# A change to a kernel

A Trainium2 kernel in raw Bass. Each change is traced through the code before it is run; then its result is given, and at the end why.

## The inputs

The reference program's inputs, by name, type and shape:

~~~text
x: float32 [1250, 1024]
src: int32 [21250]
dst: int32 [21250]
edge_weight: float32 [21250]
L0_gnn_bias: float32 [1024]
L0_ffn_router_w: float32 [8, 1024]
L0_ffn_w1: float32 [8, 512, 1024]
L0_ffn_b1: float32 [8, 512]
L0_ffn_w2: float32 [8, 1024, 512]
L0_ffn_b2: float32 [8, 1024]
~~~

## The kernel

This version passes the check below. Parts that the changes do not touch are left out, as marked.

~~~python
from contextlib import ExitStack
import concourse.bass as bass
from concourse import mybir
ALU = mybir.AluOpType
ACT = mybir.ActivationFunctionType
AX = mybir.AxisListType
F32 = mybir.dt.float32
F16 = mybir.dt.float16
I32 = mybir.dt.int32
U32 = mybir.dt.uint32
P = 128
N = 1250
D = 1024
KB = D // P
NE = 21250
E = 8
F = 512
FB = F // P
HALF = 512
EPS = 1e-5
SCALE = 64.0
TILES = (N + P - 1) // P
LAST = N - P
REPEAT = P * TILES - N
WIN = 64
WINS = D // WIN
GRP = 4
LEAST = 3
CHUNKS = (NE + P - 1) // P
NCH = 172
FAR = 2 ** 20
BIG = 512.0
CAP = N // P * P + 2 * P
DUMP = E * CAP
TILES_MAX = (2 * N + E * (P - 1)) // P
TMAX = 32
UNITS = 8
RING = UNITS // 2
MAGIC = 0x5F3759DF
H_ID, H_TRI, H_ONE, H_ONE2, H_IOTA, H_END = 0, 128, 256, 384, 512, 512 + D
S_ID, S_I64, S_I16, S_I8, S_CH, S_EB, S_MASK, S_DUMP, S_IT, S_SC, S_END = (
    0, 128, 192, 208, 216, 220, 228, 238, 258, 290, 291)
class Chain:
    def __init__(self, eng, sem, per):
        self.eng, self.sem, self.per, self.base, self.n = eng, sem, per, 0, 0
    def start(self, index):
        assert self.n in (0, self.per), (self.n, self.per)
        self.base, self.n = index * self.per, 0
    def inc(self, ins):
        self.n += 1
        ins.then_inc(self.sem, 1)
    def link(self, ins):
        self.inc(ins)
        self.eng.wait_ge(self.sem, self.base + self.n)
    def link_apart(self, ins, passed):
        self.link(ins)
        self.eng.sem_inc(passed, 1)
def build_program(nc, x, src, dst, edge_w, bias, router, w1u, w2u, b1, b2, c16, c32, ci, cl, out):
    ctx = ExitStack()
    with ctx:
        def sb(name, shape, dt):
            return ctx.enter_context(nc.sbuf_tensor(name, shape, dt))
        def sem(name):
            return ctx.enter_context(nc.semaphore(name))
        lists = nc.dram_tensor("lists", [DUMP + 4 * P, 4], I32).ap()
        rows = nc.dram_tensor("rows", [N, D], I32).ap()
        acc = nc.dram_tensor("acc", [N + P, D], F32).ap()
        k16 = sb("k16", [P, H_END], F16)
        k32 = sb("k32", [P, S_END], F32)
        kdest = sb("kdest", [P, 4 * TILES], I32)
        slots = sb("slots", [P, 2, 2, UNITS, D], F16)
        wT = slots[:, 1]
        dst1h = slots[:, 0].rearrange("p a b c -> p (a b c)")[:, 0:NCH * WIN].rearrange("p (c n) -> p c n", n=WIN)
        late = sb("late", [P, NCH * 2 * WIN], F16)
        stat = late[:].rearrange("p (c n) -> p c n", n=2 * WIN)
        BCOLS = E * (F + D)
        brow = late[:, 0:BCOLS]
        xs = late[:, BCOLS:BCOLS + 2 * D]
        staging = sb("staging", [P, UNITS, D], F32)
        rows16 = staging[:, RING:UNITS, :].rearrange("p r n -> p (r n)").bitcast(F16).rearrange(
            "p (a h n) -> p a h n", a=2, h=2)
        ring1h = sb("ring1h", [P, 2 * GRP, D], F16)
        x1 = ring1h[:].rearrange("p r n -> p (r n)").bitcast(F32)[:, 0:2 * D].rearrange("p (r n) -> p r n", n=D)
        spare = ring1h[:, GRP:2 * GRP, :].rearrange("p r n -> p (r n)").bitcast(F32)
        quant = spare[:, 0:8 * P].rearrange("p (h q n) -> p h q n", h=2, q=4)
        b12 = spare[0:12, 0:D].bitcast(F16).rearrange("p (a n) -> p a n", a=2)
        tt = spare[0:1, D:D + 2 * TMAX * E].rearrange("p (a i e) -> p a i e", a=2, e=E)
        xin = sb("xin", [P, 2, D], F32)
        xb = sb("xb", [P, 2, D], F32)
# ... lines 90 to 95 left out
        wsum = xln2[:]
        row1 = rows16[:, 0]
        row2 = rows16[:, 1]
        xTs = sb("xTs", [P, 3, 2, KB, P], F16)
        xT = xTs[:, 0:2]
        x2T = xTs[:, 2]
        srcw_flat = xTs[:].rearrange("p a b c d -> p (a b c d)").bitcast(F32)[:, 0:WINS * NCH]
# ... lines 103 to 121 left out
        brow12 = row2[0:12, 0, :].bitcast(F32)
        rw = sb("rw", [P, KB, E], F32)
        rws = sb("rws", [P, KB, 2 * E], F16)
        bn6 = sb("bn6", [P, 2, 2, 6], F32)
        mv = sb("mv", [P, 2, 2], F32)
# ... lines 127 to 148 left out
        ents = sb("ents", [P, 8, 4], I32)
        gidx = sb("gidx", [P, 1], I32)
        dest_i = sb("dest_i", [P, 1], I32)
        psA = ctx.enter_context(nc.psum_tensor("psA", [P, 2, HALF], F32))
        psT = ctx.enter_context(nc.psum_tensor("psT", [P, 2, KB, P], F16))
        psW = ctx.enter_context(nc.psum_tensor("psW", [P, 4, HALF], F32))
        psG = (psA[:].rearrange("p a n -> p (a n)"), psW[:, 2:4, :].rearrange("p a n -> p (a n)"))
        psR = psW[:, 0]
        psK = psW[:, 1]
        psH = psW[:, 2]
        psHT = psW[:, 3].bitcast(F16).rearrange("p (s f n) -> p s f n", s=2, f=FB)
        s = {}
        for name in """k32_in consts_in edges_in biases_in brow_in bcast_in pads_set brow_zero quant_done edges_turned
                       parts_done dst1h_done wtab_done range_turned range_done range_row stat_hi_done stat_lo_done
                       win_merged dve_passed pool_passed act_passed brought wsplit_done xln_done hi1_done lo1_done xb_done t1_done t1_copied
                       gnn_done x1_done stats_done xln2_done hi2_done lo2_done t2_done t2_copied router_done
                       nb_done exp_done gate_done mask_done rank_done slot_done count_done table_done rws_done
                       lists_set b12_lo mcum_zero wsplit_hi gidx_done
                       lo_done hi_done ents_in xs_in xs_done l1_done gelu_done hhi_done hlo_done ht_done ht_copied l2_done
                       y_done dest_done y_added out_done
                       xsT_copied c_edge c_rng c_ln c_rt c_rk c_tab c_row""".split():
            s[name] = sem(name)
        S = s
        src1h_ready = [sem(f"src1h_ready{g}") for g in range(GRP)]
        src1h_used = [sem(f"src1h_used{g}") for g in range(GRP)]
        x_in = [sem(f"x_in{h}") for h in range(2)]
        x1_out = [sem(f"x1_out{h}") for h in range(2)]
        row_out = [sem(f"row_out{h}") for h in range(2)]
        listed = [sem(f"listed{h}") for h in range(2)]
        unit_in = [sem(f"unit_in{r}") for r in range(UNITS)]
        ident = k16[:, H_ID:H_ID + P]
        tri = k16[:, H_TRI:H_TRI + P]
        ones = k16[:, H_ONE:H_ONE + P]
        ones2 = k16[:, H_ONE2:H_ONE2 + P]
        iota1 = k16[:, H_IOTA:H_IOTA + D]
        scale_col = k32[:, S_SC:S_SC + 1]
        ident32 = k32[:, S_ID:S_ID + P]
        def tile_start(t):
            return P * t - REPEAT * (t // (TILES - 1))
        def tiles(body, eng):
            body(0, 0)
            body(1, 1)
            with eng.Fori(1, TILES // 2 - 1) as i:
                body(2 * i, 0)
                body(2 * i + 1, 1)
            for t in range(TILES - 2, TILES + 2):
                body(t, t % 2)
        def within(v, low, high):
            return v if isinstance(v, int) else v.with_bounds(min_val=low, max_val=high)
        def known(t, low):
            return t >= low if isinstance(t, int) else True
        def below(t, high):
            return t < high if isinstance(t, int) else True
        def stats_for(eng, w, stat_group):
            both = eng.value_load(wpack[0:1, 1, bass.ds(w, 1)], min_val=0, max_val=2 ** 12)
            begin, end = within(both >> 6, 0, NCH // GRP), within(both & 63, 0, NCH // GRP)
            with eng.If(end > begin):
                with eng.Fori(begin, end) as g:
                    stat_group(within(g, 0, NCH // GRP - 1))
        def window_range(eng, w):
            v = eng.value_load(wpack[0:1, 0, bass.ds(w, 1)], min_val=2, max_val=2 ** 24)
            return (within((v >> 6) & 255, 0, NCH - LEAST * GRP), within(v & 63, LEAST, NCH // GRP),
                    within(v >> 14, 0, WINS * NCH // GRP))
        block = ctx.enter_context(nc.Block())
        @block.sync
        def _(sp):
            full = NE // P - P
            rest = NE - (P + full) * P
            sp.dma_start(k32[:], c32).then_inc(S["k32_in"], 16)
            for j, a in enumerate((src, dst)):
                sp.dma_start(edge_i[:, 0, j, :], a[0:P * P].rearrange("(c e) -> c e", e=P)).then_inc(S["edges_in"], 16)
            sp.dma_start(edge_f[:, 0, :], edge_w[0:P * P].rearrange("(c e) -> c e", e=P)).then_inc(S["edges_in"], 16)
            sp.wait_ge(S["pads_set"], 1)
            for j, a in enumerate((src, dst)):
                sp.dma_start(edge_i[0:full, 1, j, :],
                             a[P * P:(P + full) * P].rearrange("(c e) -> c e", e=P)).then_inc(S["edges_in"], 16)
                sp.dma_start(edge_i[full:full + 1, 1, j, 0:rest],
                             a[(P + full) * P:NE].rearrange("(c e) -> c e", c=1)).then_inc(S["edges_in"], 16)
            sp.dma_start(edge_f[0:full, 1, :],
                         edge_w[P * P:(P + full) * P].rearrange("(c e) -> c e", e=P)).then_inc(S["edges_in"], 16)
            sp.dma_start(edge_f[full:full + 1, 1, 0:rest],
                         edge_w[(P + full) * P:NE].rearrange("(c e) -> c e", c=1)).then_inc(S["edges_in"], 16)
            sp.dma_start(k16[:], c16).then_inc(S["consts_in"], 16)
            sp.dma_start(kdest[:], ci).then_inc(S["consts_in"], 16)
            sp.dma_start(rw[:], router).then_inc(S["biases_in"], 16)
            sp.dma_start(brow12[0:4, :], b1).then_inc(S["biases_in"], 16)
            sp.dma_start(brow12[4:12, :], b2).then_inc(S["biases_in"], 16)
            for r in range(RING):
                sp.dma_start(staging[:, r, :], w1u[r, :, :]).then_inc(unit_in[r], 16)
            sp.dma_start(lists, cl).then_inc(S["lists_set"], 16)
            def load_x(t):
                sp.wait_ge(S["xb_done"], t - 1)
                sp.wait_ge(S["xln_done"], t - 1)
                sp.dma_start(xin[:, t % 2, :], x[bass.ds(tile_start(t), P), :]).then_inc(x_in[t % 2], 16)
            def load_unit(e, u, place):
                w = w1u if u < 4 else w2u
                sp.dma_start(staging[:, place, :], w[bass.ds(4 * e + u % 4, 1), :, :].rearrange("a p n -> (a p) n")
                             ).then_inc(unit_in[place], 16)
            load_x(2)
            for t in range(TILES + 1):
# ... lines 249 to 255 left out
                if u == TILES - 1:
                    sp.wait_ge(x1_out[1 - u % 2], 16 * (TILES // 2))
                    sp.wait_ge(row_out[1 - u % 2], 16 * (TILES // 2))
                if u >= 0:
                    sp.wait_ge(S["x1_done"], u + 1)
                    sp.dma_start(acc[bass.ds(tile_start(u), P), :], x1[:, u % 2, :]).then_inc(x1_out[u % 2], 16)
                if t + 3 < TILES:
                    load_x(t + 3)
                if u >= 0:
                    sp.wait_ge(S["lo2_done"], u + 1)
                    sp.dma_start(rows[bass.ds(tile_start(u), P), :], row2[:, u % 2, :].bitcast(I32)
                                 ).then_inc(row_out[u % 2], 16)
            sp.wait_ge(S["brow_zero"], 1)
            sp.wait_ge(S["b12_lo"], 1)
            for j in range(2):
                sp.dma_start(brow[32 * j:32 * j + 1, :].rearrange("o (r n) -> o r n", n=D), b12[:, j, :]
                             ).then_inc(S["brow_in"], 16)
            sp.wait_ge(S["t2_done"], TILES)
            for h in range(2):
                sp.wait_ge(row_out[h], 16 * (TILES // 2))
            sp.wait_ge(S["xs_in"], 16)
            for u in range(RING, UNITS):
                load_unit(1, u, u)
            with sp.Fori(2, E) as e:
                for u in range(UNITS):
                    sp.wait_ge(S["lo_done"], UNITS * (e - 1) + u + 1)
                    load_unit(e, u, u)
            tiles_used = sp.value_load(fmisc[0:1, 1, E - 1:E], min_val=E, max_val=TILES_MAX)
# ... lines 284 to 287 left out
        def _(pool):
            pool.memset(edge_i[:, 1], FAR)
            pool.memset(edge_f[:, 1, :], 0.0).then_inc(S["pads_set"], 1)
            pool.memset(ent[:], 0).then_inc(S["mcum_zero"], 1)
            pool.memset(mcum[:, 0, :], 0.0).then_inc(S["mcum_zero"], 1)
            def stat_group(g):
                shape = [P, GRP, WIN]
                pool.tensor_tensor(stat[:, bass.ds(GRP * g, GRP), WIN:2 * WIN], dst1h[:, bass.ds(GRP * g, GRP), :],
                                   whl[:, 1, bass.ds(GRP * g, GRP)].unsqueeze(2).to_broadcast(shape), ALU.mult
                                   ).then_inc(S["stat_lo_done"], GRP)
            def merge(j):
                pool.wait_ge(S["brought"], 2 * j + 2)
                if not isinstance(j, int) or j > 0:
                    pool.wait_ge(S["wsplit_done"], j)
                pool.tensor_tensor(wsum, whigh, wlow, ALU.add).then_inc(S["win_merged"], 1)
            def split_low(j):
                pool.wait_ge(S["wsplit_hi"], j + 1)
                hi = wT[:, 0, bass.ds(j, 1), :].rearrange("p a n -> p (a n)")
                lo = wT[:, 1, bass.ds(j, 1), :].rearrange("p a n -> p (a n)")
                pool.tensor_tensor(lo, wsum, hi, ALU.subtract).then_inc(S["wsplit_done"], 1)
            def low1(t, h):
                pool.wait_ge(S["hi1_done"], t + 1)
                pool.tensor_tensor(row1[:, h, D:2 * D], xln[:], row1[:, h, 0:D], ALU.subtract
                                   ).then_inc(S["lo1_done"], 1)
            def bias_sum(t, h):
                pool.wait_ge(x_in[h], 16 * (t // 2 + 1))
                if known(t, 2):
                    pool.wait_ge(S["x1_done"], t - 1)
                pool.tensor_tensor(xb[:, h, :], xin[:, h, :], biasb[:], ALU.add).then_inc(S["xb_done"], 1)
            pool.wait_ge(S["bcast_in"], 16)
            bias_sum(0, 0)
            low1(0, 0)
# ... lines 320 to 333 left out
                split_low(j)
            def scatter(t, h):
                pool.wait_ge(S["slot_done"], t + 1)
                pool.wait_ge(S["gate_done"], t + 1)
                pool.sem_inc(S["pool_passed"], 1)
                for c in range(2):
                    pool.indirect_dma_start(
                        lists, bass.IndirectOffsetOnAxis(ap=slot_i[:, h, c:c + 1], axis=0), ent[:, h, c, :], None
                    ).then_inc(listed[h], 16)
            def gnn_tile(t, h):
                if below(t, TILES - 1):
                    bias_sum(t + 1, 1 - h)
                if isinstance(t, int) and t == 1:
                    pool.wait_ge(S["gnn_done"], 1)
                    pool.memset(brow, 0.0).then_inc(S["brow_zero"], 1)
                if known(t, 1) and below(t, TILES + 1):
                    low2(t - 1, 1 - h)
                if below(t, TILES - 2):
                    low1(t + 2, h)
                if known(t, 2):
                    scatter(t - 2, h)
            def low2(t, h):
                pool.wait_ge(S["hi2_done"], t + 1)
                pool.tensor_tensor(row2[:, h, D:2 * D], xln2[:], row2[:, h, 0:D], ALU.subtract
                                   ).then_inc(S["lo2_done"], 1)
            pool.wait_ge(S["lists_set"], 16)
            tiles(gnn_tile, pool)
            def gather(i):
                pool.wait_ge(S["ents_in"], 16 * (i + 1))
                if not (isinstance(i, int) and i == 0):
                    pool.wait_ge(S["xs_done"], i)
                    pool.wait_ge(S["xs_in"], 16 * i)
                pool.tensor_copy(gidx[:], ents[:, bass.ds(i & 7, 1), 0:1].rearrange("p a n -> p (a n)")
                                 ).then_inc(S["gidx_done"], 1)
                pool.wait_ge(S["gidx_done"], i + 1)
                pool.sem_inc(S["pool_passed"], 1)
                pool.indirect_dma_start(xs.bitcast(I32), None, rows, bass.IndirectOffsetOnAxis(ap=gidx[:, 0:1], axis=0)
                                        ).then_inc(S["xs_in"], 16)
            for h in range(2):
# ... lines 373 to 380 left out
            def add_rows(i):
                pool.wait_ge(S["y_added"], 16 * i)
                pool.tensor_copy(dest_i[:], ents[:, bass.ds(i & 7, 1), 1:2].rearrange("p a n -> p (a n)")
                                 ).then_inc(S["dest_done"], 1)
                pool.wait_ge(S["dest_done"], i + 1)
                pool.wait_ge(S["y_done"], i + 1)
                pool.sem_inc(S["pool_passed"], 1)
                pool.indirect_dma_start(acc, bass.IndirectOffsetOnAxis(ap=dest_i[:, 0:1], axis=0), yout, None,
                                        compute_op=ALU.add).then_inc(S["y_added"], 16)
# ... lines 390 to 394 left out
        def _(act):
            def norm1(t, h, scales):
                if known(t, 1):
                    act.wait_ge(S["lo1_done"], t)
                act.activation(xln[:], xin[:, h, :], ACT.Identity, bias=scales[:, 1:2], scale=scales[:, 0:1]
                               ).then_inc(S["xln_done"], 1)
                act.wait_ge(S["xln_done"], t + 1)
                if known(t, 2):
                    act.wait_ge(S["t1_done"], t - 1)
                act.copy(row1[:, h, 0:D], xln[:]).then_inc(S["hi1_done"], 1)
            for h in range(2):
                act.dma_start(xin[:, h, :], x[h * P:(h + 1) * P, :]).then_inc(x_in[h], 16)
            act.dma_start(biasb[:], bias.to_broadcast([P, D])).then_inc(S["bcast_in"], 16)
            act.wait_ge(S["stats_done"], 1)
            norm1(0, 0, ab0[:, 0])
# ... lines 410 to 413 left out
            def stat_group(g):
                one4, to4 = dst1h[:, bass.ds(GRP * g, GRP), :], stat[:, bass.ds(GRP * g, GRP), :]
                w4 = whl[:, 0, bass.ds(GRP * g, GRP)]
                for k in range(GRP):
                    ins = act.activation(to4[:, k, 0:WIN], one4[:, k, :], ACT.Copy, scale=w4[:, k:k + 1])
                ins.then_inc(S["stat_hi_done"], GRP)
            def bring(w, h):
                _, groups, before = window_range(act, w)
                act.wait_ge(src1h_used[GRP - 1], before + groups + 2)
                if h == 0 and not (isinstance(w, int) and w == 0):
                    act.wait_ge(S["win_merged"], w // 2)
                here = slice(WIN * h, WIN * h + WIN)
                act.copy(whigh[here], psW[0:WIN, 2 * h:2 * h + 2, :].rearrange("p a n -> p (a n)"))
                act.copy(wlow[here], psW[WIN:2 * WIN, 2 * h:2 * h + 2, :].rearrange("p a n -> p (a n)")
                         ).then_inc(S["brought"], 1)
            def split_high(j):
                act.wait_ge(S["win_merged"], j + 1)
                act.copy(wT[:, 0, bass.ds(j, 1), :].rearrange("p a n -> p (a n)"), wsum).then_inc(S["wsplit_hi"], 1)
# ... lines 432 to 446 left out
            def norm2(t, h, scales):
                if known(t, 1):
                    act.wait_ge(S["lo2_done"], t)
                act.activation(xln2[:], x1[:, h, :], ACT.Identity, bias=scales[:, 1:2], scale=scales[:, 0:1]
                               ).then_inc(S["xln2_done"], 1)
                act.wait_ge(S["xln2_done"], t + 1)
                if known(t, 2):
                    act.wait_ge(row_out[h], 16 * (t // 2))
                act.copy(row2[:, h, 0:D], xln2[:]).then_inc(S["hi2_done"], 1)
            def copy_t2(t):
                act.wait_ge(S["t2_done"], t + 1)
                if known(t, 1):
                    act.wait_ge(S["router_done"], t)
                act.copy(x2T, psT[:]).then_inc(S["t2_copied"], 1)
            def gnn_tile(t, h):
                if known(t, 2) and below(t, TILES):
                    high_unit(t - 2)
                if known(t, 2):
                    copy_t2(t - 2)
                if below(t, TILES + 1):
                    act.wait_ge(S["stats_done"], t + 2)
                if known(t, 1) and below(t, TILES + 1):
                    norm2(t - 1, 1 - h, ab[:, h, :, 1])
                if known(t, 2):
                    act.wait_ge(S["nb_done"], t - 1)
                    if known(t, 3):
                        act.wait_ge(S["gate_done"], t - 2)
                    act.activation(ex[:], m8[:, 1:2], ACT.Exp, bias=nb[:], scale=1.0 / SCALE).then_inc(S["exp_done"], 1)
                if below(t, TILES - 2):
                    norm1(t + 2, h, ab[:, h, :, 0])
            def high_unit(u):
                r = u % RING
                act.wait_ge(unit_in[r], 16 * (u // RING + 1))
                act.activation(slots[:, 0, 0, u, :], staging[:, r, :], ACT.Copy, scale=SCALE).then_inc(S["hi_done"], 1)
# ... lines 481 to 484 left out
            def load_entries(i):
                row = 0 if isinstance(i, int) and i == 0 else act.value_load(
                    ftab[0:1, 1, i:i + 1] if isinstance(i, int) else ftab[0:1, 1, bass.ds(i, 1)], min_val=0,
                    max_val=DUMP + 3 * P)
                if not (isinstance(i, int) and i == 0):
                    act.wait_ge(S["ents_in"], 16 * i)
                act.dma_start(ents[:, bass.ds(i & 7, 1), :].rearrange("p a n -> p (a n)"), lists[bass.ds(row, P), :]
                              ).then_inc(S["ents_in"], 16)
# ... lines 493 to 497 left out
            def gelu(i):
                act.wait_ge(S["l1_done"], i + 1)
                act.activation(hgelu, psH, ACT.Gelu, scale=1.0 / SCALE).then_inc(S["gelu_done"], 1)
                act.wait_ge(S["gelu_done"], i + 1)
                act.copy(hsplit[:, 0, :], hgelu).then_inc(S["hhi_done"], 1)
            def gated(i):
                act.wait_ge(S["l2_done"], i + 1)
                if not (isinstance(i, int) and i == 0):
                    act.wait_ge(S["y_added"], 16 * i)
                act.activation(yout, psA[:].rearrange("p a n -> p (a n)"), ACT.Copy,
                               scale=ents[:, bass.ds(i & 7, 1), 2:3].rearrange("p a n -> p (a n)").bitcast(F32)
                               ).then_inc(S["y_done"], 1)
            def next_weights(i, units):
                fresh = act.value_load(ftab[0:1, 2, bass.ds(i, 1)], min_val=0, max_val=1)
                e = act.value_load(ftab[0:1, 0, bass.ds(i, 1)], min_val=0, max_val=E - 1)
                with act.If(fresh * (E - 1 - e) > 0):
                    for u in units:
                        act.wait_ge(unit_in[u], 16 * e + (48 if u < RING else 16))
                        to = slots[:, bass.ds((e + 1) & 1, 1), 0, u, :].rearrange("p a n -> p (a n)")
                        act.activation(to, staging[:, u, :], ACT.Copy, scale=SCALE).then_inc(S["hi_done"], 1)
# ... lines 518 to 528 left out
        def _(dve):
# ... lines 530 to 535 left out
            def bn(src_tile, kind):
                for b in range(2):
                    c_ln.inc(dve.bn_stats(bn6[:, kind, b, :], src_tile[:, b * HALF:(b + 1) * HALF]))
# ... lines 539 to 564 left out
            L = c_edge.link
            dve.wait_ge(S["edges_in"], 16 * 9)
            dve.wait_ge(S["k32_in"], 16)
            c_edge.start(0)
            L(dve.tensor_scalar(tmp_i, edge_i[:, :, 1, :], 6, None, ALU.arith_shift_right))
# ... lines 570 to 573 left out
            L(dve.tensor_scalar(quant[:, :, 3, :], edge_f, SCALE, None, ALU.mult))
            dve.engine_nop().then_inc(S["quant_done"], 1)
            R = c_rng.link
            c_rng.start(0)
# ... lines 578 to 587 left out
            dve.engine_nop().then_inc(S["range_done"], 1)
            dve.wait_ge(S["edges_turned"], 1)
            L(dve.tensor_copy(eT, psA[:].rearrange("p a n -> p (a n)").rearrange("p (q n) -> p q n", q=4)))
            L(dve.tensor_copy(whi16[:], eT[:, 3, :]))
# ... lines 592 to 598 left out
            filled = [0]
            def R(ins):
                c_rng.inc(ins)
                w = filled[0]
                if w < WINS:
                    c_edge.inc(dve.scalar_tensor_tensor(srcw[:, w, :], eT[:, 0, 0:NCH], float(w), eT[:, 2, 0:NCH],
                                                        ALU.is_equal, ALU.mult))
                    filled[0] += 1
                dve.wait_ge(S["c_rng"], c_rng.base + c_rng.n)
            dve.wait_ge(S["range_turned"], 1)
            R(dve.tensor_reduce(lohiT[:], psT[0:2 * WINS, 0].rearrange("p a n -> p (a n)").bitcast(F32)[:, 0:P], AX.X, ALU.max))
            dve.engine_nop().then_inc(S["range_row"], 1)
            dve.wait_ge(S["range_turned"], 2)
            R(dve.tensor_copy(wrow[:, 0:2, :].rearrange("p a w -> p (a w)"),
                              psT[0:1, 1].rearrange("p a n -> p (a n)").bitcast(F32)[:, 0:2 * WINS]))
            R(dve.scalar_tensor_tensor(wrow[:, 2, :], wrow[:, 0, :], -1.0, wrow[:, 1, :], ALU.mult, ALU.min))
            R(dve.tensor_scalar(wrow[:, 2, :], wrow[:, 2, :], float(NCH - LEAST * GRP), None, ALU.min))
# ... lines 616 to 637 left out
            dve.wait_ge(S["c_edge"], c_edge.base + c_edge.n)
            dve.wait_ge(S["consts_in"], 32)
            def onehots(g, w, c):
                hot4 = ring1h[:, bass.ds(GRP * (g & 1), GRP), :]
                src4 = srcw_flat[:, bass.ds(w * NCH + c, GRP)]
                for k in range(GRP):
                    dve.wait_ge(src1h_used[k], g + 1)
                    dve.tensor_scalar(hot4[:, k, :], iota1, src4[:, k:k + 1], None, ALU.is_equal
                                      ).then_inc(src1h_ready[k], 1)
            def window(w):
                first, groups, before = window_range(dve, w)
                for j in range(LEAST):
                    onehots(before + j, w, within(first + GRP * j, 0, NCH - GRP))
                with dve.If(groups > LEAST):
                    with dve.Fori(LEAST, groups) as j:
                        onehots(before + j, w, within(first + GRP * j, 0, NCH - GRP))
            with dve.Fori(0, WINS // 2) as i:
                window(2 * i)
                window(2 * i + 1)
            dve.wait_ge(S["brought"], WINS)
            dve.wait_ge(S["biases_in"], 48)
            c_tab.start(0)
            T_ = c_tab.link
            T_(dve.tensor_scalar(rws[:, :, 0:E], rw[:], SCALE, None, ALU.mult))
            T_(dve.scalar_tensor_tensor(rws[:, :, E:2 * E], rw[:], SCALE, rws[:, :, 0:E], ALU.mult, ALU.subtract))
            T_(dve.tensor_scalar(b12[:, 0, :], brow12[:], SCALE, None, ALU.mult))
            T_(dve.scalar_tensor_tensor(b12[:, 1, :], brow12[:], SCALE, b12[:, 0, :], ALU.mult, ALU.subtract))
            dve.engine_nop().then_inc(S["rws_done"], 1)
            dve.engine_nop().then_inc(S["b12_lo"], 1)
            def copy_t1(t, h):
                dve.wait_ge(S["t1_done"], t + 1)
                if known(t, 2):
                    dve.wait_ge(S["gnn_done"], t - 1)
                dve.tensor_copy(xT[:, h], psT[:]).then_inc(S["t1_copied"], 1)
            def rank_slots(t, h):
                dve.wait_ge(S["rank_done"], t + 1)
                if known(t, 2):
                    dve.wait_ge(listed[h], 32 * (t // 2))
                c_rk.start(t)
                c_rk.link(dve.tensor_tensor(pos[:, 0, :], psK[:, 0:E], k32[:, S_EB:S_EB + E], ALU.add))
                c_rk.inc(dve.tensor_tensor(pos[:, 1, :], pos[:, 0, :], pick[:, 0, :], ALU.mult))
                c_rk.link(dve.tensor_tensor(pos[:, 2, :], pos[:, 0, :], pick[:, 1, :], ALU.mult))
                c_rk.link(dve.tensor_reduce(slotf[:], pos[:, 1:3, :], AX.X, ALU.add))
                dve.tensor_tensor(slot_i[:, h, :], slotf[:], dump_cols(t), ALU.add).then_inc(S["slot_done"], 1)
            def dump_cols(t):
                return k32[:, bass.ds(2 * t + S_DUMP, 2)]
            def mask_col(t):
                return k32[:, bass.ds(t + S_MASK, 1)]
            def entry_cols(t):
                return kdest[:, bass.ds(4 * t, 4)].rearrange("p (c a) -> p c a", a=2)
            def route(t, h):
                dve.wait_ge(S["router_done"], t + 1)
                c_rt.start(t)
                K = c_rt.link
# ... lines 692 to 712 left out
            def low_unit(t):
                dve.wait_ge(S["hi_done"], t - 1)
                u = t - 2
                hi = slots[:, 0, 0, bass.ds(u, 1), :].rearrange("p a n -> p (a n)")
                lo = slots[:, 0, 1, bass.ds(u, 1), :].rearrange("p a n -> p (a n)")
                st = staging[:, bass.ds(u % RING, 1), :].rearrange("p a n -> p (a n)")
                dve.scalar_tensor_tensor(lo, st, SCALE, hi, ALU.mult, ALU.subtract).then_inc(S["lo_done"], 1)
            def residual(t, h):
                dve.wait_ge(S["gnn_done"], t + 1)
                dve.wait_ge(S["xb_done"], t + 1)
                if known(t, 2):
                    dve.wait_ge(x1_out[h], 16 * (t // 2))
                    dve.wait_ge(S["xln2_done"], t - 1)
                dve.scalar_tensor_tensor(x1[:, h, :], psG[h], 1.0 / SCALE, xb[:, h, :],
                                         ALU.mult, ALU.add).then_inc(S["x1_done"], 1)
            def gnn_tile(t, h):
                one, two = below(t, TILES - 2), known(t, 1) and below(t, TILES + 1)
                if two:
                    residual(t - 1, 1 - h)
                if one or two:
                    c_ln.start(t + 1)
                if one:
                    dve.wait_ge(x_in[h], 16 * (t // 2 + 2))
                    bn(xin[:, h, :], 0)
                if two:
                    dve.wait_ge(S["x1_done"], t)
                    bn(x1[:, 1 - h, :], 1)
                if known(t, 2):
                    dve.wait_ge(S["xln_done"], t if below(t, TILES) and not isinstance(t, int) else min(t, TILES))
                    dve.wait_ge(S["xln2_done"], t - 2 if below(t, TILES + 2) and not isinstance(t, int) else t - 2)
                if one or two:
                    first = 0 if one else 1
                    kinds = 2 if one and two else 1
                    scales(first, kinds, ab[:, h, 0, first:first + kinds], ab[:, h, 1, first:first + kinds])
                if known(t, 2) and below(t, TILES):
                    low_unit(t)
                if known(t, 2):
                    route(t - 2, h)
                if below(t, TILES - 1):
                    copy_t1(t + 1, 1 - h)
                if known(t, 2):
                    rank_slots(t - 2, h)
            dve.wait_ge(S["mcum_zero"], 2)
            copy_t1(0, 0)
            tiles(gnn_tile, dve)
            dve.wait_ge(S["count_done"], 1)
            T_(dve.tensor_copy(cnts[:, 0, :], psR[0:1, 0:E]))
            T_(dve.tensor_scalar(cnts[:, 1, :], cnts[:, 0, :], float(P - 1), None, ALU.add))
            T_(dve.tensor_copy(cnti[:, 0, :], cnts[:, 1, :]))
            T_(dve.tensor_scalar(cnti[:, 0, :], cnti[:, 0, :], 7, None, ALU.arith_shift_right))
            T_(dve.tensor_scalar(cnts[:, 2, :], cnti[:, 0, :], 1.0, None, ALU.max))
            T_(dve.memset(cnts[:, 3, :], 1.0))
            T_(dve.tensor_tensor_scan(cnts[:, 4, :], cnts[:, 3, :], cnts[:, 2, :], 0.0, ALU.mult, ALU.add))
            T_(dve.tensor_copy(fmisc[:, 1, :], cnts[:, 4, :]))
            T_(dve.tensor_scalar(fmisc[:, 2, :], cnts[:, 4, :], -1.0, None, ALU.add))
            T_(dve.tensor_tensor(fmisc[:, 0, :], cnts[:, 0, :], k32[0:1, S_EB:S_EB + E], ALU.add))
# ... lines 769 to 782 left out
            def copy_rows(i):
                dve.wait_ge(S["xs_done"], i + 1)
                dve.tensor_copy(xsT, psT[:]).then_inc(S["xsT_copied"], 1)
            def split_h(i):
                dve.wait_ge(S["hhi_done"], i + 1)
                dve.tensor_tensor(hsplit[:, 1, :], hgelu, hsplit[:, 0, :], ALU.subtract).then_inc(S["hlo_done"], 1)
            def copy_h(i):
                dve.wait_ge(S["ht_done"], i + 1)
                dve.tensor_copy(hT[:, :, 0:FB, :], psHT).then_inc(S["ht_copied"], 1)
# ... lines 792 to 795 left out
            def next_weights(i, units):
                fresh = dve.value_load(ftab[0:1, 2, bass.ds(i, 1)], min_val=0, max_val=1)
                e = dve.value_load(ftab[0:1, 0, bass.ds(i, 1)], min_val=0, max_val=E - 1)
                with dve.If(fresh * (E - 1 - e) > 0):
                    for u in units:
                        dve.wait_ge(S["hi_done"], UNITS * (e + 1) + u + 1)
                        base = slots[:, bass.ds((e + 1) & 1, 1), :, u, :].rearrange("p a s n -> p (a s) n")
                        dve.scalar_tensor_tensor(base[:, 1, :], staging[:, u, :], SCALE, base[:, 0, :],
                                                 ALU.mult, ALU.subtract).then_inc(S["lo_done"], 1)
# ... lines 805 to 811 left out
        def _(pe):
            pe.wait_ge(S["quant_done"], 1)
            turned = psA[:].rearrange("p a n -> p (a n)").rearrange("p (q h n) -> p q h n", q=4, h=2)
            for q in range(4):
                for h in range(2):
                    ins = pe.transpose(turned[:, q, h, :], quant[:, h, q, :], ident32)
            ins.then_inc(S["edges_turned"], 1)
            pe.wait_ge(S["range_done"], 1)
            pe.transpose(psT[0:2 * WINS, 0].rearrange("p a n -> p (a n)").bitcast(F32)[:, 0:P], lohi[:], ident32
                         ).then_inc(S["range_turned"], 1)
            pe.wait_ge(S["range_row"], 1)
            pe.transpose(psT[0:1, 1].rearrange("p a n -> p (a n)").bitcast(F32)[:, 0:2 * WINS], lohiT[:],
                         ident32[0:2 * WINS, 0:2 * WINS]).then_inc(S["range_turned"], 1)
            for k in range(GRP):
                pe.sem_inc(src1h_used[k], 2)
            pe.wait_ge(S["wtab_done"], 1)
            def group(g, c, h, start):
                st4 = stat[:, bass.ds(c, GRP), :]
                hot4 = ring1h[:, bass.ds(GRP * (g & 1), GRP), :]
                pe.wait_ge(S["stat_hi_done"], c + GRP)
                pe.wait_ge(S["stat_lo_done"], c + GRP)
                for k in range(GRP):
                    pe.wait_ge(src1h_ready[k], g + 1)
                    st, hot = st4[:, k, :], hot4[:, k, :]
                    for b in range(2):
                        ins = pe.matmul(psW[:, 2 * h + b, :], st, hot[:, b * HALF:(b + 1) * HALF],
                                        start=(start and k == 0), stop=False, skip_group_check=True)
                    ins.then_inc(src1h_used[k], 1)
            def window(w, h):
                first, groups, before = window_range(pe, w)
                if not isinstance(w, int):
                    pe.wait_ge(S["brought"], w - 1)
                for j in range(LEAST):
                    group(before + j, within(first + GRP * j, 0, NCH - GRP), h, j == 0)
                with pe.If(groups > LEAST):
                    with pe.Fori(LEAST, groups) as j:
                        group(before + j, within(first + GRP * j, 0, NCH - GRP), h, False)
            window(0, 0)
            window(1, 1)
            with pe.Fori(1, WINS // 2) as i:
                window(2 * i, 0)
                window(2 * i + 1, 1)
            def turn(rows, out_t, done):
                for part in range(2):
                    for k in range(KB):
                        ins = pe.transpose(out_t[:, part, k, :], rows[:, part * D + k * P:part * D + (k + 1) * P], ident)
                ins.then_inc(done, 1)
            def turn1(t, h):
                pe.wait_ge(S["lo1_done"], t + 1)
                if known(t, 1):
                    pe.wait_ge(S["t1_copied"], t)
                if known(t, 3):
                    pe.wait_ge(S["t2_copied"], t - 2)
                turn(row1[:, h, :], psT, S["t1_done"])
            def rank(t, h):
                pe.wait_ge(S["mask_done"], t + 1)
                if known(t, 1):
                    pe.wait_ge(S["slot_done"], t)
                pe.matmul(psK[:, 0:E], tri, mk[:, 0, :], start=True, stop=False)
                pe.matmul(psK[:, 0:E], ones, mcum[:, h, :], start=False, stop=True).then_inc(S["rank_done"], 1)
            def turn2(t, h):
                pe.wait_ge(S["lo2_done"], t + 1)
                pe.wait_ge(S["t1_copied"], t + 3 if below(t, TILES - 2) and not isinstance(t, int) else min(t + 3, TILES))
                if known(t, 1):
                    pe.wait_ge(S["t2_copied"], t)
                turn(row2[:, h, :], psT, S["t2_done"])
            def router_mm(t):
                pe.wait_ge(S["t2_copied"], t + 1)
                if known(t, 1):
                    pe.wait_ge(S["mask_done"], t)
                for part in range(2):
                    for k in range(KB):
                        ins = pe.matmul(psR[:, 0:2 * E], x2T[:, part, k, :], rws[:, k, :],
                                        start=(part == 0 and k == 0), stop=(part == 1 and k == KB - 1))
                ins.then_inc(S["router_done"], 1)
            def products(t, h, blocks):
                for k in blocks:
                    for part, wpart in ((0, 0), (0, 1), (1, 0)):
                        for b in range(2):
                            ins = pe.matmul(psG[h][:, b * HALF:(b + 1) * HALF], xT[:, h, part, k, :],
                                            wT[:, wpart, k, b * HALF:(b + 1) * HALF],
                                            start=(k == 0 and part == 0 and wpart == 0), stop=(k == KB - 1 and part == 1))
                if blocks[-1] == KB - 1:
                    ins.then_inc(S["gnn_done"], 1)
            def gnn_tile(t, h):
                now = below(t, TILES)
                if now:
                    pe.wait_ge(S["t1_copied"], t + 1)
                    if known(t, 2):
                        pe.wait_ge(S["x1_done"], t - 1)
                    products(t, h, (0, 1))
                if known(t, 2):
                    turn2(t - 2, h)
                if now:
                    products(t, h, (2, 3))
                if known(t, 2):
                    router_mm(t - 2)
                if below(t, TILES - 1):
                    turn1(t + 1, 1 - h)
                if now:
                    products(t, h, (4, 5))
                if known(t, 2):
                    rank(t - 2, h)
                if now:
                    products(t, h, (6, 7))
            pe.wait_ge(S["wsplit_done"], WINS // 2)
            pe.wait_ge(S["rws_done"], 1)
            turn1(0, 0)
            tiles(gnn_tile, pe)
            pe.wait_ge(S["mask_done"], TILES)
            pe.matmul(psR[:, 0:E], ones, mcum[:, 0, :], start=True, stop=True).then_inc(S["count_done"], 1)
            pe.wait_ge(S["table_done"], 1)
            pe.wait_ge(S["brow_in"], 32)
            last = pe.value_load(fmisc[0:1, 2, E - 1:E], min_val=E - 1, max_val=TILES_MAX - 1)
            def turn_rows(i):
                pe.wait_ge(S["xs_in"], 16 * (i + 1))
                if not (isinstance(i, int) and i == 0):
                    pe.wait_ge(S["xsT_copied"], i)
                turn(xs, psT, S["xs_done"])
            def layer1(i, e):
                pe.wait_ge(S["xsT_copied"], i + 1)
                if not (isinstance(i, int) and i == 0):
                    pe.wait_ge(S["gelu_done"], i)
                pe.wait_ge(S["lo_done"], UNITS * e + RING)
                slot = slots[:, bass.ds(e & 1, 1)].rearrange("p o a b n -> p (o a) b n")
                pe.matmul(psH, ones2, brow[:, bass.ds(e * F, F)], start=True, stop=False)
                for k in range(KB):
                    cols = slice((k % 2) * F, (k % 2) * F + F)
                    for part, wpart in ((0, 0), (0, 1), (1, 0)):
                        ins = pe.matmul(psH, xsT[:, part, k, :], slot[:, wpart, k // 2, cols],
                                        start=False, stop=(k == KB - 1 and part == 1))
                ins.then_inc(S["l1_done"], 1)
            def turn_h(i):
                pe.wait_ge(S["hlo_done"], i + 1)
                if not (isinstance(i, int) and i == 0):
                    pe.wait_ge(S["ht_copied"], i)
                for part in range(2):
                    for f in range(FB):
                        ins = pe.transpose(psHT[:, part, f, :], hsplit[:, part, f * P:(f + 1) * P], ident)
                ins.then_inc(S["ht_done"], 1)
            def layer2(i, e):
                pe.wait_ge(S["ht_copied"], i + 1)
                if not (isinstance(i, int) and i == 0):
                    pe.wait_ge(S["y_done"], i)
                pe.wait_ge(S["lo_done"], UNITS * e + UNITS)
                slot = slots[:, bass.ds(e & 1, 1)].rearrange("p o a b n -> p (o a) b n")
                for b in range(2):
                    pe.matmul(psA[:, b, :], ones2, brow[:, bass.ds(E * F + e * D + b * HALF, HALF)], start=True, stop=False)
                for f in range(FB):
                    for part, wpart in ((0, 0), (0, 1), (1, 0)):
                        for b in range(2):
                            ins = pe.matmul(psA[:, b, :], hT[:, part, f, :], slot[:, wpart, 4 + f, b * HALF:(b + 1) * HALF],
                                            start=False, stop=(f == FB - 1 and part == 1))
                ins.then_inc(S["l2_done"], 1)
            turn_rows(0)
            layer1(0, 0)
# ... lines 968 to 971 left out
                e1 = pe.value_load(ftab[0:1, 0, bass.ds(i + 1, 1)], min_val=0, max_val=E - 1)
                layer1(i + 1, e1)
                turn_rows(i + 2)
                layer2(i, e0)
                turn_h(i + 1)
            layer2(last, E - 1)
def constants(np):
    p = np.arange(P)
    k16 = np.zeros((P, H_END), np.float16)
    k16[:, H_ID:H_ID + P] = np.eye(P)
    k16[:, H_TRI:H_TRI + P] = p[:, None] < p[None, :]
    k16[:, H_ONE:H_ONE + P] = 1
    k16[0, H_ONE2:H_ONE2 + P] = 1
    k16[32, H_ONE2:H_ONE2 + P] = 1
    k16[:, H_IOTA:H_IOTA + D] = np.arange(1, D + 1)
    k32 = np.zeros((P, S_END), np.float32)
    k32[:, S_ID:S_ID + P] = np.eye(P)
    k32[:, S_I64:S_I64 + WIN] = np.arange(WIN)
    k32[:, S_I16:S_I16 + WINS] = np.arange(WINS)
    k32[:, S_I8:S_I8 + E] = np.arange(E)
    for h in range(2):
        k32[:, S_CH + h] = BIG - (p + P * h)
        k32[:, S_CH + 2 + h] = p + P * h + 1
    k32[:, S_EB:S_EB + E] = np.arange(E) * CAP
    k32[:, S_MASK:S_MASK + TILES] = 1
    k32[:REPEAT, S_MASK + TILES - 1] = 0
# ... lines 998 to 1006 left out
    pads[:, 1] = N + np.arange(DUMP + 4 * P) % P
    return k16, k32, kd, pads
def kernel(x, src, dst, edge_weight, L0_gnn_bias, L0_ffn_router_w, L0_ffn_w1, L0_ffn_b1, L0_ffn_w2, L0_ffn_b2):
    import numpy as np
    import concourse.bacc as bacc
    from concourse.bass_utils import run_bass_kernel_spmd
    def lay(a):
        return np.ascontiguousarray(a)
    k16, k32, kd, pads = constants(np)
    w1 = np.asarray(L0_ffn_w1).transpose(0, 2, 1).reshape(E, UNITS // 2, 2, P, F).transpose(0, 1, 3, 2, 4)
    w2 = np.asarray(L0_ffn_w2).transpose(0, 2, 1)
    arrays = {
        "x": lay(x), "src": lay(src), "dst": lay(dst), "edge_w": lay(edge_weight),
        "bias": lay(np.asarray(L0_gnn_bias).reshape(1, D)),
        "router": lay(np.asarray(L0_ffn_router_w).reshape(E, KB, P).transpose(2, 1, 0)),
        "w1u": lay(w1.reshape(E * UNITS // 2, P, 2 * F)), "w2u": lay(w2.reshape(E * FB, P, D)),
        "b1": lay(np.asarray(L0_ffn_b1).reshape(E * F // D, D)), "b2": lay(L0_ffn_b2),
        "c16": k16, "c32": k32, "ci": kd, "cl": pads,
    }
    nc = bacc.Bacc("TRN2", target_bir_lowering=False, num_devices=1)
    args = {name: nc.dram_tensor(name, a.shape, mybir.dt.from_np(a.dtype), kind="ExternalInput").ap()
            for name, a in arrays.items()}
    out = nc.dram_tensor("out", (N, D), F32, kind="ExternalOutput").ap()
# ... lines 1030 to 1033 left out
~~~

## The check

Each version is built for the chip and then run in the instruction-level simulator with its race detector on. The run must end, and the outputs must be finite and agree with the reference within bounds. A version can fail by a data race, a semaphore race, a deadlock, NaN or inf, wrong values, a read of memory that it has not written, or a refusal by the build. The simulator fills memory that was never written with NaN and refuses most reads of bytes that still belong to an earlier tile.

## Change 1, to the kernel above

~~~diff
--- before.py
+++ after.py
@@ -654,6 +654,12 @@
             with dve.Fori(0, WINS // 2) as i:
                 window(2 * i)
                 window(2 * i + 1)
+            def copy_t1(t, h):
+                dve.wait_ge(S["t1_done"], t + 1)
+                if known(t, 2):
+                    dve.wait_ge(S["gnn_done"], t - 1)
+                dve.tensor_copy(xT[:, h], psT[:]).then_inc(S["t1_copied"], 1)
+            copy_t1(0, 0)
             dve.wait_ge(S["brought"], WINS)
             dve.wait_ge(S["biases_in"], 48)
             c_tab.start(0)
@@ -664,11 +670,6 @@
             T_(dve.scalar_tensor_tensor(b12[:, 1, :], brow12[:], SCALE, b12[:, 0, :], ALU.mult, ALU.subtract))
             dve.engine_nop().then_inc(S["rws_done"], 1)
             dve.engine_nop().then_inc(S["b12_lo"], 1)
-            def copy_t1(t, h):
-                dve.wait_ge(S["t1_done"], t + 1)
-                if known(t, 2):
-                    dve.wait_ge(S["gnn_done"], t - 1)
-                dve.tensor_copy(xT[:, h], psT[:]).then_inc(S["t1_copied"], 1)
             def rank_slots(t, h):
                 dve.wait_ge(S["rank_done"], t + 1)
                 if known(t, 2):
@@ -753,7 +754,6 @@
                 if known(t, 2):
                     rank_slots(t - 2, h)
             dve.wait_ge(S["mcum_zero"], 2)
-            copy_t1(0, 0)
             tiles(gnn_tile, dve)
             dve.wait_ge(S["count_done"], 1)
             T_(dve.tensor_copy(cnts[:, 0, :], psR[0:1, 0:E]))
@@ -825,6 +825,18 @@
             for k in range(GRP):
                 pe.sem_inc(src1h_used[k], 2)
             pe.wait_ge(S["wtab_done"], 1)
+            def turn(rows, out_t, done):
+                for part in range(2):
+                    for k in range(KB):
+                        ins = pe.transpose(out_t[:, part, k, :], rows[:, part * D + k * P:part * D + (k + 1) * P], ident)
+                ins.then_inc(done, 1)
+            def turn1(t, h):
+                pe.wait_ge(S["lo1_done"], t + 1)
+                if known(t, 1):
+                    pe.wait_ge(S["t1_copied"], t)
+                if known(t, 3):
+                    pe.wait_ge(S["t2_copied"], t - 2)
+                turn(row1[:, h, :], psT, S["t1_done"])
             def group(g, c, h, start):
                 st4 = stat[:, bass.ds(c, GRP), :]
                 hot4 = ring1h[:, bass.ds(GRP * (g & 1), GRP), :]
@@ -846,23 +858,12 @@
                 with pe.If(groups > LEAST):
                     with pe.Fori(LEAST, groups) as j:
                         group(before + j, within(first + GRP * j, 0, NCH - GRP), h, False)
+            turn1(0, 0)
             window(0, 0)
             window(1, 1)
             with pe.Fori(1, WINS // 2) as i:
                 window(2 * i, 0)
                 window(2 * i + 1, 1)
-            def turn(rows, out_t, done):
-                for part in range(2):
-                    for k in range(KB):
-                        ins = pe.transpose(out_t[:, part, k, :], rows[:, part * D + k * P:part * D + (k + 1) * P], ident)
-                ins.then_inc(done, 1)
-            def turn1(t, h):
-                pe.wait_ge(S["lo1_done"], t + 1)
-                if known(t, 1):
-                    pe.wait_ge(S["t1_copied"], t)
-                if known(t, 3):
-                    pe.wait_ge(S["t2_copied"], t - 2)
-                turn(row1[:, h, :], psT, S["t1_done"])
             def rank(t, h):
                 pe.wait_ge(S["mask_done"], t + 1)
                 if known(t, 1):
@@ -912,11 +913,12 @@
                     products(t, h, (4, 5))
                 if known(t, 2):
                     rank(t - 2, h)
+                if isinstance(t, int) and t == 0:
+                    pe.wait_ge(S["wsplit_done"], WINS // 2)
+                    pe.wait_ge(S["rws_done"], 1)
                 if now:
                     products(t, h, (6, 7))
-            pe.wait_ge(S["wsplit_done"], WINS // 2)
-            pe.wait_ge(S["rws_done"], 1)
-            turn1(0, 0)
+            pe.wait_ge(S["wsplit_done"], WINS // 2 - 1)
             tiles(gnn_tile, pe)
             pe.wait_ge(S["mask_done"], TILES)
             pe.matmul(psR[:, 0:E], ones, mcum[:, 0, :], start=True, stop=True).then_inc(S["count_done"], 1)
~~~

### Trace

1. Hunks in order.
   - DVE: `copy_t1` is defined earlier, and `copy_t1(0, 0)` now runs right after the window loop, before `brought` and `biases_in`. It touches psT, `xT[:, 0]`, `t1_done` and `t1_copied`.
   - DVE: the old definition and the old call after `mcum_zero` go away.
   - PE: `turn` and `turn1` are defined after `wtab_done`, and `turn1(0, 0)` now runs before `window(0, 0)`. It touches `row1[:, 0]`, `ident` in k16, and both psT banks.
   - PE: `wsplit_done >= 8` and `rws_done >= 1` move into tile 0 before `products(0, 0, (6, 7))`. Before the tiles only `wsplit_done >= 7` remains.

2. Partial weights: does tile 0 read a block of wT before it is written?
   - `split_low(j)` writes block j and increments `wsplit_done` once. It waits `wsplit_hi >= j + 1`, so the high half of j is covered too.
   - At 7, blocks 0 to 6 are ready. Tile 0 reads 0,1, then 2,3, then 4,5; the count of 8 is awaited before 6,7.
   - Later trips (t = 1, a middle t = 4, t = 9) come after 8.
   - `pe.wait_ge(S["wsplit_done"], WINS // 2)` closes this.

3. Moved `rws_done`: its readers are in `router_mm`, first called at t = 2. That follows tile 0 on the PE, so the wait still precedes it.

4. PSUM in tile 0.
   - `psG[0]` is psA, last read by the DVE copy into eT; srcw is derived from that before the windows.
   - psW[:, 2:4] is first used by products at t = 1, after count 8, when every `bring` is done.
   - psT is rewritten by `turn1(1, 1)` only after `t1_copied >= 1`. No bank conflict arises here.

5. srcw overlap: `srcw_flat` takes 16 * 172 * 4 = 11008 bytes of xTs, and `xT[:, 0]` is bytes 0 to 4095, that is windows 0 to 5. Does the DVE copy overwrite values an earlier onehot still reads?
   - Group g waits `src1h_used[k] >= g + 1` with a start of 2, so group g - 2 has finished.
   - At most the last two groups are open, and window 15 has at least 3 groups; its bytes start at 15 * 688 = 10320. They are disjoint from the copy.

6. Deadlock: `turn1(0, 0)` needs `lo1_done >= 1`. Pool's `low1(0, 0)` needs ACT's `norm1(0, 0)`, which needs `stats_done >= 1`. ACT runs that norm before its printed `stat_group` definition, and PE windows need those stats, so stats_done already had to precede the windows. On DVE, `t1_done >= 1` comes from a PE instruction issued before the windows. No cycle is visible.

7. psT's earlier content: the DVE reads the range transposes with `tensor_reduce` and `tensor_copy` into wrow, each followed by a c_rng wait. PE waits `wtab_done`, whose increment lies in left-out lines; presumably it follows wrow, from which the window table comes.

8. Operands of the moved transpose: `row1[:, 0]` is ordered by `lo1_done`. What orders `ident`?
   - `ident = k16[:, H_ID:H_ID + P]` is written by `sp.dma_start(k16[:], c16).then_inc(S["consts_in"], 16)`.
   - The PE, printed from its first line, never waits `consts_in`. Its earlier transposes use `ident32` from k32, covered by DVE's `k32_in` wait.
   - The printed `dve.wait_ge(S["consts_in"], 32)` stands just before `onehots`. Formerly PE reached `turn1` through `src1h_ready` and `rws_done`, both incremented after it.
   - Now PE passes only `quant_done`, `range_done`, `range_row`, `wtab_done` and `lo1_done`. The first three are incremented above that DVE wait, and `wtab_done` is needed before any window.
   - The `lo1_done` chain (x_in, bcast_in, stats_done, hi1_done) shows no consts wait either.

9. Could another DMA's completion stand in? The k16 DMA is issued after the edge DMAs, and `edges_in >= 144` covers only those nine. The Trainium skill's DMA page says DMAs, even on one engine, are not ordered and only the full completion semaphore shows data landed. So nothing printed orders the k16 write with the PE read. Left-out DVE lines could hold an earlier consts wait, but the later one would then be redundant.

10. Weighing: weight blocks, psT, srcw and semaphore counts hold. The unordered read of `ident` by `turn1(0, 0)` is met first. The table work before it probably lets the DMA land in time, so values would likely be right and no NaN read; the race detector is expected to report k16 written by DMA and read by PE without an ordering.

Verdict before the run: it fails with a data race (chance of passing: 10 in 100).

### Result

The version failed with a data race.

~~~text
RaceCondition: Single-core race (core 0)
READ(k16) without proper synchronization with prior op WRITE(k16) that updates consts_in to 16, but this READ only waited on consts_in >= 0. The prior op is SDMA packets on HWDGE queue of SP (qSPDynamicHW) engines 0,1,2,3,4,5,6,7,8,9,10,11,12,13,14,15 (#10 on engine 0).
Prior Instruction I-63 :  SP DMACopy out=[dt.float16@k16_set:[[1536, 128], [1, 1536]]] in=[dt.float16@c16_set:[[1536, 128], [1, 1536]]] queue=qSPDynamicHW mode=Copy oob_is_err=True cce_op=AluOpType.bypass single_packet=False ant_dge_precooked=True  update:S[consts_in]+=16
Current Instruction I-3920 :  PE Matmult wait:S[lo1_done]>=1 out=[dt.float16@psT_set:[[2048, 128], [1, 128]]] in=[dt.float16@k16_set:[[1536, 128], [1, 128]], dt.float16@staging_set+8192:[[16384, 128], [1, 128]]] start_tensor_calc=True stop_tensor_calc=True is_transpose=True tile_size=(128, 128) tile_position=(0, 0) 
~~~

## Trying a fix

Step 8 found this fault: WRITE(k16) is I-63, the SP DMA that updates consts_in to 16; READ(k16) is I-3920, the transpose of `turn1(0, 0)`, waiting only for lo1_done >= 1. The PE needs consts_in >= 32, because the k16 and kdest DMAs share that semaphore.

~~~diff
--- before.py
+++ after.py
@@ -859,4 +859,5 @@
                     with pe.Fori(LEAST, groups) as j:
                         group(before + j, within(first + GRP * j, 0, NCH - GRP), h, False)
+            pe.wait_ge(S["consts_in"], 32)
             turn1(0, 0)
             window(0, 0)
~~~

Only the k16 and kdest DMAs are printed as raising consts_in, so 32 counts both full completions and orders every later PE read of k16. Neither DMA depends on the PE, so the wait closes no cycle. The remaining risk is a fault hidden behind the first: psT against its earlier reads, which rests on left-out lines around wtab_done, or the partial wsplit_done wait. The printed orders favour a pass. Chance of passing: 87 in 100.

The patched version passed the check.

The run confirms that `pe.wait_ge(S["consts_in"], 32)` orders the k16 load before the early transpose; the patched version was not run on a chip. The patch cures the fault and keeps the whole change. It gives up only the freedom to start `turn1(0, 0)` before kdest too has landed. The same wait on the DVE before its `range_row` increment would also order the read, but would hold the table work. The partial `wsplit_done` wait was not tested alone.

## Why change 1 failed

The deciding rule comes from the Trainium skill's page "DMA: Bandwidth & Descriptors": data has landed only once the full completion increment has arrived. Before the change, `src1h_ready` and `rws_done`, both raised after the DVE's own wait, carried that order to the PE.

A chip could therefore transpose with a partly loaded identity. The table work before the call may leave time for the load, but no wait makes sure of it. This was not run on a chip.

The trace in hindsight. The forecast before the run was right. Step 8 decided it, and step 9 ruled out another DMA standing in.

Recounted: 9 edge DMAs give 144, srcw takes 11008 bytes, window 15 starts at 10320 against 4096 bytes for `xT[:, 0]`, and blocks 0 to 6 are ready at `wsplit_done` 7.

Step 7's order for wrow and step 9's doubt about an earlier consts wait rested on left-out lines. The message settles the second. The patched version keeps the early transpose, the early `copy_t1(0, 0)` and the split `wsplit_done` waits, and passes the check with them. That run bears out the conclusions of steps 2 to 7 together, though it tests none of them alone.

To carry over. When an instruction moves earlier on its queue, list every operand, constants such as an identity included, and find which wait ordered each operand's load before. A wait on another engine counts only through a semaphore raised after it and awaited before the new place.
